# Two convolution layers with per-group normalisation, first-layer weights generated from parameters

A Trainium2 kernel in raw Bass, and a series of changes to it. Each change is traced through the code, then its result is given.

Images are held in SBUF by pairs, two pairs to a quad, and each quad passes through two normalised convolutions. The scalar engine forms channel sums, applies the normalisation and makes the high halves of streams and weights; the vector engine does the row transforms, low halves, small statistics and output combination. The tensor engine runs eight products per quad for layer 1 and four per pair for layer 2, and reduces the statistics into PSUM bank 7, in the order listed in `READS`. Every engine has its own instruction stream, and counted semaphores such as `conv_mm`, `s_done`, `stat_mm` and `stat_read` order them. `MARK` records `dve_w` counts while the vector block is built, and blocks built later wait on those counts.

## The inputs

The reference program's inputs, by name, type and shape:

~~~text
x: float32 [16, 32, 48, 48]
L0_conv_weight: float32 [32, 32, 3]
L0_conv_bias: float32 [32]
L1_conv_weight: float32 [32, 32, 5, 5]
~~~

## The kernel

This version passes the check below. Parts that the changes do not touch are left out, as marked.

~~~python
from contextlib import ExitStack
import numpy as np
import concourse.bass as bass
from concourse import mybir
ALU = mybir.AluOpType
ACT = mybir.ActivationFunctionType
AX_X = mybir.AxisListType.X
F32 = mybir.dt.float32
F16 = mybir.dt.float16
BF16 = mybir.dt.bfloat16
I32 = mybir.dt.int32
P = 128
B, C, H, W = 16, 32, 48, 48
RB = P // C
T = H // RB
IMG = 2
NP = B // IMG
NQ = NP // 2
QI = 2 * IMG
ROW = IMG * W
PAIR = T * ROW
GROUPS = 16
N_GROUP = (C // GROUPS) * H * W
# ... lines 24 to 27 left out
NE = KB1 * RB
NW2 = KB2 * RB
OUTN = 384
# ... lines 31 to 39 left out
X_SCALE = 64.0
W_SCALE = 4096.0
W2_SCALE = W_SCALE / P
UNIT = 1.0 / (X_SCALE * W_SCALE)
FIRST1 = (-2.0 / 9.0 * UNIT, UNIT / 180.0, UNIT / 180.0)
EVEN_ROWS = ((1.0, 1.0, 1.0), (1.0, 4.0, 16.0), (32.0, 8.0, 2.0))
ODD_ROWS = ((1.0, 1.0, 1.0), (2.0, 8.0, 32.0), (16.0, 4.0, 1.0))
OUT_FACTORS = (1 / 2, -1 / 2, 1.0, -1.0)
NF = len(OUT_FACTORS)
EPS = 1e-5
ROUND = 12582912.0
ROOT_BITS = float(0x5F3759DF + 6 * 2**23)
TWO_PI = 6.2831850
SMALL = 10
WARMING = 13
ZDMA = 6
BANKS1 = (0, 1, 2, 3, 4, 0, 1, 5)
BANKS2 = ((6, 2, 3, 0), (1, 4, 5, 6))
def table_constants():
# ... lines 59 to 64 left out
    fac = np.tile(np.array(OUT_FACTORS) / (X_SCALE * W_SCALE), (P, 1))
    return np.concatenate([yy, yy * yy, mask, gm, fac], axis=1).astype(np.float32)
def build(nc, x, w0, bias, w1, tables, out):
    with ExitStack() as ctx:
        def sb(name, shape, dt=F32):
            return ctx.enter_context(nc.sbuf_tensor(name, shape, dt))
        def sem(name):
            return ctx.enter_context(nc.semaphore(name))
        X = sb("X", [P, NP * PAIR])
        P1 = sb("P1", [P, NT1, ROWS1 * ROW])
        NZ, NPAD = (T + 1) * ROW, (T + 1) * ROW2
        work = sb("work", [P, 6 * K1 * P])
        Z = [work[:, b * NZ:(b + 1) * NZ] for b in range(2)]
# ... lines 78 to 80 left out
        SLOT = {1: 0, 2: 1, 3: 2, 4: 3, 5: 4, 6: 5}
# ... lines 82 to 113 left out
        def ca_rows(k):
            return ca[:, k - 1, :].rearrange("p (e o) -> p e o", o=C)
# ... lines 116 to 130 left out
        banks = ctx.enter_context(nc.psum_tensor("banks", [P, 8, 512], F32))
        STAT = {1: banks[:, 7, 0:2 * QI], 2: banks[:, 7, 2 * QI:4 * QI]}
        WMEAN = banks[:, 7, 4 * QI:4 * QI + 1]
        READS = ((1, 0), (1, 1), "mean", (1, 2), (2, 0), (1, 3), (2, 1), (2, 2), (2, 3))
# ... lines 135 to 170 left out
        def pair(n):
            return X[:, n * PAIR:(n + 1) * PAIR]
        def image(n, i):
            return pair(n).rearrange("p (t m x) -> p t m x", t=T, m=IMG)[:, :, i, :]
        def dram_rows(dram, n, i, k):
            return dram[n * IMG + i:n * IMG + i + 1].rearrange("m c (t k) x -> k (m c) t x", k=RB)[k]
        def rows(n, i, k):
            return image(n, i)[k * C:(k + 1) * C]
        def tiled1(v):
            return v.rearrange("p (t y) -> p t y", t=NT1)
        def d1(k):
            return P1[:, :, k * ROW:(k + 1) * ROW]
        def d1_two(k):
            return P1[:, :, k * ROW:(k + 2) * ROW]
        def part_two(k):
            return parts[k][:, :].rearrange("p (t y) -> p t y", t=NT1)
        def odd(k):
            return part_two(k)[:, :, 0:ROW]
        def even(k):
            return part_two(k)[:, :, ROW:2 * ROW]
        def s1_at(i):
            return tiled1(s32_1[:, i, :])
        def out1(qd, k):
            return X[:, 2 * qd * PAIR:2 * (qd + 1) * PAIR].rearrange("p (t y) -> p t y", y=ROW)[:, k:k + 3 * M1 + 1:M1, :]
        def d2(n, k):
            return P2[n % 2].rearrange("p (r y) -> p r y", y=ROW2)[:, k:k + 3 * M2 + 1:M2, :]
        def out2(n, k):
            return pair(n).rearrange("p (t y) -> p t y", y=ROW)[:, k:k + 3 * M2 + 1:M2, :]
        def tiled2(v):
            return v.rearrange("p (t y) -> p t y", t=TILES2)
        def block1(b):
            return ker[:, :, b * P:(b + 1) * P]
        def slot(j):
            return work[:, SLOT[j] * K1 * P:(SLOT[j] + 1) * K1 * P].rearrange("p (k e) -> p k e", k=K1)
        def weight1(i):
            return block1(0) if i == 0 else block1(2) if i == 7 else slot(i)
        def per_output(v, n):
            return v[:, :].unsqueeze(1).to_broadcast([P, n, C])
        def per_row(v):
            return v.unsqueeze(2).to_broadcast([P, NE, C])
        def per_chan(v):
            return v.unsqueeze(1).to_broadcast([P, NE, C])
# ... lines 213 to 216 left out
        def w2_at(i):
            return g2t[:, i, :, :].rearrange("p j (e o) -> p j e o", o=C)
        def flat2(v):
            return v.rearrange("p j e -> p (j e)")
        PADDED2 = ((1, 1 + W, 1, 0, W, 1), (0, W2, W2 - 1, 1, 3, 1), (W + 1, W + 3, 1, W - 2, W - 4, -1))
        block = ctx.enter_context(nc.Block())
        def wait(eng, s, v):
            if v <= 0:
                return
            eng.wait_ge(s, v)
        MARK = {}
        @block.sync
        def _(sp):
            def load(n):
                for i in range(IMG):
                    for k in range(RB):
                        sp.dma_start(rows(n, i, k), dram_rows(x, n, i, k)).then_inc(x_loaded[n * IMG + i], 16)
            def shift(n):
                zf, src = Z[n % 2], pair(n)
                sp.wait_ge(out_done[1], 20 * (n // 2 + 1))
                wait(sp, norm_done[2], IMG * (n - 1))
                done = z_loaded[n % 2]
                sp.dma_start(zf[C:P, 0:PAIR], src[0:P - C, :]).then_inc(done, 16)
                sp.dma_start(zf[0:C, ROW:ROW + PAIR], src[P - C:P, :]).then_inc(done, 16)
                ends = ((0, 0, 1), (1, T, H - 2), (2, T, H - 3), (3, T, 2))
                for k, t, r in ends:
                    kr, tr = r % RB, r // RB
                    sp.dma_start(zf[k * C:(k + 1) * C, t * ROW:(t + 1) * ROW],
                                 src[kr * C:(kr + 1) * C, tr * ROW:(tr + 1) * ROW]).then_inc(done, 16)
            def store(n, last=False):
                sp.wait_ge(out_done[2], 5 * (n + 1))
                for i in range(IMG):
                    for k in range(RB // 2) if last else range(RB):
                        sp.dma_start(dram_rows(out, n, i, k), rows(n, i, k)).then_inc(stored, 16)
            for k in range(2):
                sp.dma_start(prm[k * C:(k + 1) * C], w0.rearrange("o c j -> c o j")).then_inc(prm_loaded, 16)
            load(0)
            load(1)
            sp.wait_ge(stage_zero, 1)
            for k in range(RB):
                sp.dma_start(stage[k * C:(k + 1) * C, :, k * K2:k * K2 + K2 * K2],
                             w1.rearrange("o c i j -> c o (i j)")).then_inc(stage_loaded, 16)
            for k in range(RB):
                sp.dma_start(bias_c[1][k * C:(k + 1) * C, :], bias.rearrange("(o i) -> o i", i=1)).then_inc(bias_loaded, 16)
            for n in range(2, NP):
                load(n)
            for qd in range(NQ):
                shift(2 * qd)
                shift(2 * qd + 1)
                if qd > 0:
                    store(2 * qd - 2)
                    store(2 * qd - 1)
            store(NP - 2)
            store(NP - 1, last=True)
            sp.wait_ge(stored, 16 * RB * IMG * NP)
        @block.vector
        def _(dve):
            count = [0]
            def done(ins):
                count[0] += 1
                ins.then_inc(dve_w, 1)
            def stage_end():
                dve.wait_ge(dve_w, count[0])
            tt, ts, stt = nc.vector.tensor_tensor, nc.vector.tensor_scalar, nc.vector.scalar_tensor_tensor
            def angles():
# ... lines 282 to 291 left out
            def covariance():
# ... lines 293 to 319 left out
                stage_end()
                MARK["quadratic"] = count[0]
            def exponents():
                mul = ALU.mult
# ... lines 324 to 329 left out
                stage_end()
                MARK["centre"] = count[0]
                btf = bt[:, :, :].rearrange("p e o -> p (e o)")
                taps = iter(range(1 - PAD1, K1))
                def next_exponent():
# ... lines 335 to 337 left out
                    if t < 0:
                        done(tt(ca_rows(-t), centre, per_chan(ak[:, -t - 1, :]), ALU.add))
                        MARK["offset", -t] = count[0]
                        return
                    if t == PAD1:
# ... lines 343 to 349 left out
                    if t % 3 == 2:
                        MARK["exponents", t // 3] = count[0]
                first_stats(next_exponent)
                for _ in range(K1):
                    next_exponent()
            def kernel_group(g):
                dve.wait_ge(exp_done, g + 1)
                at = slice(3 * g, 3 * g + 3)
                done(tt(slot(2)[:, at, :], block1(0)[:, at, :], block1(2)[:, at, :], ALU.add))
                stage_end()
                done(tt(slot(1)[:, at, :], slot(2)[:, at, :], block1(1)[:, at, :], ALU.add))
                stage_end()
                done(nc.vector.tensor_reduce(ksg[:, g, :], slot(1)[:, at, :].rearrange("p k (r o) -> p o (k r)", o=C), AX_X, ALU.add))
                stage_end()
                if g > 0:
# ... lines 365 to 371 left out
            def by_output(v):
                return v.rearrange("p k (r o) -> p k r o", o=C)
            def rs_for(taps):
                return rs[:, :].unsqueeze(1).unsqueeze(1).to_broadcast([P, taps, RB, C])
            def scaled(v, key, first=0, taps=K1):
                at = slice(first, first + taps)
                done(tt(by_output(v[:, at, :]), by_output(v[:, at, :]), rs_for(taps), ALU.mult))
                MARK[key] = count[0]
            def made(j, *args):
                done(stt(slot(j), *args))
                MARK["weights", j] = count[0]
            def low_kernel(k):
                i = S1[k]
                for g in range(G1) if k == 0 else (0,):
                    dve.wait_ge(wh1_done, G1 * k + g + 1 if k == 0 else G1 + k)
                    at = slice(3 * g, 3 * g + 3) if k == 0 else slice(0, K1)
                    tt(wl[1][:, i, :].rearrange("p (k e) -> p k e", k=K1)[:, at, :], weight1(i)[:, at, :],
                       wh[1][:, i, :].rearrange("p (k e) -> p k e", k=K1)[:, at, :], ALU.subtract).then_inc(wl1_done, 1)
            def layer2_largest():
                dve.wait_ge(stage_loaded, 16 * RB)
                done(nc.vector.tensor_reduce(wmax[:, :], stage[:, :, :].rearrange("p o e -> p (o e)"), AX_X, ALU.max,
                                             apply_absolute_value=True))
                MARK["largest2"] = count[0]
            def layer2_sums():
                dve.wait_ge(stage_loaded, 16 * RB)
                for i, op in ((1, ALU.add), (2, ALU.subtract)):
                    tt(w2_at(i), block2(0), block2(1), op).then_inc(sums2_ready, 1)
            def layer2_scale():
                dve.wait_ge(stat_mm, READS.index("mean") + 1)
                ts(wclamp[:, :], WMEAN, 1e-30, None, ALU.max).then_inc(stat_read, 1)
                dve.wait_ge(stat_read, READS.index("mean"))
                done(ts(wpow[:, :], wclamp[:, :].bitcast(I32), 0x7F800000, None, ALU.bitwise_and))
                stage_end()
                done(ts(winv[:, :], wpow[:, :], -1.0, float(0x7F000000), ALU.mult, ALU.add))
                done(ts(osc2[:, :], factor_t, wpow[:, :].bitcast(F32), W_SCALE / W2_SCALE, ALU.mult, ALU.mult))
                stage_end()
                done(ts(wsc[:, :], winv[:, :].bitcast(F32), W2_SCALE, None, ALU.mult))
                stage_end()
                MARK["scale2"] = count[0]
            def low_layer2():
                dve.wait_ge(sums2_ready, 2)
                dve.wait_ge(ends2_ready, 2)
                for k, i in enumerate(S2):
                    dve.wait_ge(wh2_done, k + 1)
                    stt(wl[2][:, i, :], flat2(g2t[:, i, :, :]), wsc[:, 0:1], wh[2][:, i, :], ALU.mult,
                        ALU.subtract).then_inc(wl2_done, 1)
            def first_stats(fill):
                mean, ex2 = mom[1][:, 0, :], mom[1][:, 1, :]
                steps = [0]
                def landed(ins):
                    steps[0] += 1
                    ins.then_inc(first_step_done, 1)
                    fill()
                    dve.wait_ge(first_step_done, steps[0])
                dve.wait_ge(stat_mm, 1)
                landed(nc.vector.tensor_copy(mom[1][:, :, :].rearrange("p a b -> p (a b)"), STAT[1]))
                landed(stt(msq[1][:, :], mean, -1.0, mean, ALU.mult, ALU.mult))
                landed(tt(var[1][:, :], ex2, msq[1][:, :], ALU.add))
                landed(ts(vare[1][:, :], var[1][:, :], 0.0, EPS, ALU.max, ALU.add))
                landed(ts(rcp[1][:, :].bitcast(I32), vare[1][:, :].bitcast(I32), -0.5, ROOT_BITS, ALU.mult, ALU.add))
                for _ in range(3):
                    landed(stt(msq[1][:, :], vare[1][:, :], -0.5 / (X_SCALE * X_SCALE), rcp[1][:, :], ALU.mult, ALU.mult))
                    landed(tt(var[1][:, :], msq[1][:, :], rcp[1][:, :], ALU.mult))
                    landed(stt(rcp[1][:, :], var[1][:, :], 1.5, rcp[1][:, :], ALU.add, ALU.mult))
                nc.vector.tensor_copy(gsc[1][:, :], rcp[1][:, :]).then_inc(small[1], SMALL - 1)
                stt(gof[1][:, :], mean, -1.0, rcp[1][:, :], ALU.mult, ALU.mult).then_inc(small[1], 1)
            def small_stats(c, n):
                at = READS.index((c, n)) + 1
                dve.wait_ge(stat_mm, at)
                wait(dve, norm_done[c], QI * n)
                nc.vector.tensor_copy(mom[c][:, :, :].rearrange("p a b -> p (a b)"), STAT[c]).then_inc(stat_read, 1)
                mean, ex2 = mom[c][:, 0, :], mom[c][:, 1, :]
                dve.wait_ge(stat_read, at - 1)
                at = SMALL * n
                stt(msq[c][:, :], mean, -1.0, mean, ALU.mult, ALU.mult).then_inc(small[c], 2)
                dve.wait_ge(small[c], at + 2)
                tt(var[c][:, :], ex2, msq[c][:, :], ALU.add).then_inc(small[c], 1)
                dve.wait_ge(small[c], at + 3)
                ts(vare[c][:, :], var[c][:, :], 0.0, EPS, ALU.max, ALU.add).then_inc(small[c], 1)
                dve.wait_ge(std_done[c], n + 1 if c == 2 else n)
                nc.vector.reciprocal(rcp[c][:, :], std[c][:, :]).then_inc(small[c], 1)
                dve.wait_ge(small[c], at + 5)
                stt(msq[c][:, :], vare[c][:, :], 1.0 / (X_SCALE * X_SCALE), rcp[c][:, :], ALU.mult, ALU.mult).then_inc(small[c], 1)
                dve.wait_ge(small[c], at + 6)
                tt(var[c][:, :], msq[c][:, :], rcp[c][:, :], ALU.mult).then_inc(small[c], 1)
                dve.wait_ge(small[c], at + 7)
                ts(msq[c][:, :], var[c][:, :], -0.5, 1.5, ALU.mult, ALU.add).then_inc(small[c], 1)
                dve.wait_ge(small[c], at + 8)
                tt(gsc[c][:, :], msq[c][:, :], rcp[c][:, :], ALU.mult).then_inc(small[c], 1)
                dve.wait_ge(small[c], at + 9)
                stt(gof[c][:, :], mean, -1.0, gsc[c][:, :], ALU.mult, ALU.mult).then_inc(small[c], 1)
            def part(ins):
                ins.then_inc(parts_done, 1)
            def parts_at(qd, v):
                dve.wait_ge(parts_done, 8 * qd + v)
            def outer_sum1(qd):
                dve.wait_ge(norm_done[1], QI * (qd + 1))
                wait(dve, s_done[1], 8 * qd)
                part(tt(part_two("U"), d1_two(1), d1_two(5), ALU.add))
            def near1(qd):
# ... lines 472 to 477 left out
            def stream1(qd, i):
                wait(dve, hi_done[1], 8 * qd)
                wait(dve, lo_done[1], 8 * qd)
                if i in (1, 2):
                    parts_at(qd, 3)
                    ins = tt(s1_at(i), even("U"), odd("U"), ALU.add if i == 1 else ALU.subtract)
                elif i == 0:
                    parts_at(qd, 5)
                    ins = stt(s1_at(0), even("A"), -5.25, s1_at(0), ALU.mult, ALU.add)
                elif i == 7:
                    parts_at(qd, 6)
                    ins = stt(s1_at(7), odd("B"), -5.25, s1_at(7), ALU.mult, ALU.add)
                elif i in (3, 4):
                    parts_at(qd, 7)
                    ins = stt(s1_at(i), even("U"), 0.5, odd("U"), ALU.mult, ALU.add if i == 3 else ALU.subtract)
                else:
                    parts_at(qd, 8)
                    ins = stt(s1_at(i), odd("A"), 0.5 if i == 5 else -0.5, even("A"), ALU.mult, ALU.add)
                ins.then_inc(s_done[1], 1)
            def ends1(qd):
                wait(dve, hi_done[1], 8 * qd)
                wait(dve, lo_done[1], 8 * qd)
                part(tt(s1_at(0), d1(0), d1(6), ALU.subtract))
                part(tt(s1_at(7), d1(7), d1(1), ALU.subtract))
# ... lines 502 to 508 left out
            def low_half(c, n, k):
                i = (S1 if c == 1 else S2)[k]
                per = 8 if c == 1 else 4
                dve.wait_ge(hi_done[c], per * n + k + 1)
                src = s32_1[:, i, :] if c == 1 else s32_2[:, i, :]
                tt(lo[c][:, i, :], src, hi[c][:, i, :], ALU.subtract).then_inc(lo_done[c], 1)
            def streams2(n):
                dve.wait_ge(norm_done[2], IMG * (n + 1))
                wait(dve, hi_done[2], 4 * n)
                wait(dve, lo_done[2], 4 * n)
                tt(tiled2(s32_2[:, 1, :]), d2(n, 1), d2(n, 2), ALU.add).then_inc(s_done[2], 1)
                tt(tiled2(s32_2[:, 2, :]), d2(n, 2), d2(n, 1), ALU.subtract).then_inc(s_done[2], 1)
                tt(tiled2(s32_2[:, 0, :]), d2(n, 0), d2(n, 2), ALU.subtract).then_inc(s_done[2], 1)
                tt(tiled2(s32_2[:, 3, :]), d2(n, 1), d2(n, 3), ALU.subtract).then_inc(s_done[2], 1)
# ... lines 523 to 526 left out
            def middle1(qd, g):
                k, f = (1, 5, 7)[g], FIRST1[g]
                dve.wait_ge(conv_mm[1], 8 * qd + k + 1)
                dve.wait_ge(m_read[1], 3 * qd + g + 1)
                wait(dve, out_done[1], 20 * qd + (0, 8, 14)[g])
                stt(ps[1][:, :], product1(k), f, mb[1][:, :], ALU.mult, ALU.add).then_inc(mid_done[1], 1)
                stt(pd[1][:, :], product1(k), -f, mb[1][:, :], ALU.mult, ALU.add).then_inc(mid_done[1], 1)
            def rows1(qd, g):
                for which, src, factors in ((0, ps, EVEN_ROWS), (1, pd, ODD_ROWS)):
                    dve.wait_ge(mid_done[1], 6 * qd + 2 * g + which + 1)
                    for i in range(3):
                        k = 2 * i + which
                        if g > 0:
                            dve.wait_ge(out_done[1], 20 * qd + 8 if g == 1 else 20 * qd + 8 + 3 * which + i + 1)
                        stt(out1(qd, k), tiled1(src[1][:, :]), factors[g][i], out1(qd, k), ALU.mult, ALU.add).then_inc(out_done[1], 1)
            def end1(qd, k):
                row = 0 if k == 2 else M1 - 1
                dve.wait_ge(conv_mm[1], 8 * qd + k + 1)
                dve.wait_ge(out_done[1], 20 * qd + 6)
                stt(out1(qd, row), tiled1(product1(k)), UNIT, out1(qd, row), ALU.mult, ALU.add).then_inc(out_done[1], 1)
            def middle2(n):
                dve.wait_ge(conv_mm[2], 4 * n + 2)
                dve.wait_ge(m_read[2], n + 1)
                wait(dve, out_done[2], 5 * n)
                stt(ps[2][:, :], product2(n, 1), osc2[:, 0:1], mb[2][:, :], ALU.mult, ALU.add).then_inc(mid_done[2], 1)
                stt(pd[2][:, :], product2(n, 1), osc2[:, 1:2], mb[2][:, :], ALU.mult, ALU.add).then_inc(mid_done[2], 1)
# ... lines 553 to 556 left out
            def end2(n, k):
# ... lines 558 to 560 left out
                stt(out2(n, row), tiled2(product2(n, k)), osc2[:, k:k + 1], out2(n, row), ALU.mult, ALU.add).then_inc(out_done[2], 1)
            def streams1_near(qd):
                outer_sum1(qd)
                near1(qd)
                inner1(qd)
                far1(qd)
                stream1(qd, 1)
                stream1(qd, 2)
            def streams1_far(qd):
                ends1(qd)
                stream1(qd, 0)
                stream1(qd, 7)
                wide1(qd)
                for i in (3, 4, 5, 6):
                    stream1(qd, i)
            def low_halves(c, n, ks):
                for k in ks:
                    low_half(c, n, k)
            def first_quad():
# ... lines 580 to 606 left out
                scaled(block1(2), ("weights", 7))
                low_kernel(2)
                low_half(1, 0, 3)
                stage_end()
                done(stt(slot(4), block1(2), 4.0, block1(0), ALU.mult, ALU.add))
                stage_end()
                stream1(0, 3)
                stream1(0, 4)
                made(3, block1(1), 2.0, slot(4), ALU.mult, ALU.add)
                low_kernel(3)
                stage_end()
                made(4, block1(1), -2.0, slot(4), ALU.mult, ALU.add)
                low_half(1, 0, 4)
                low_kernel(4)
                low_half(1, 0, 5)
                stream1(0, 5)
                stream1(0, 6)
                done(stt(slot(6), block1(0), 4.0, block1(2), ALU.mult, ALU.add))
                low_kernel(5)
                middle1(0, 0)
                small_stats(1, 1)
                stage_end()
                made(5, block1(1), 2.0, slot(6), ALU.mult, ALU.add)
                low_half(1, 0, 6)
                stage_end()
                made(6, block1(1), -2.0, slot(6), ALU.mult, ALU.add)
                low_kernel(6)
                low_half(1, 0, 7)
                low_kernel(7)
                rows1(0, 0)
                end1(0, 2)
                end1(0, 3)
                streams1_near(1)
                low_halves(1, 1, range(2))
                middle1(0, 1)
                rows1(0, 1)
                layer2_largest()
                streams1_far(1)
                low_halves(1, 1, range(2, 4))
                middle1(0, 2)
                rows1(0, 2)
                low_halves(1, 1, range(4, 8))
                layer2_sums()
            def second_quad():
                layer2_scale()
                middle1(1, 0)
                rows1(1, 0)
                small_stats(1, 2)
                end1(1, 2)
                end1(1, 3)
                small_stats(2, 0)
                low_layer2()
                streams1_near(2)
                low_halves(1, 2, range(2))
                streams2(0)
                low_halves(2, 0, range(4))
                middle1(1, 1)
                rows1(1, 1)
                streams2(1)
                streams1_far(2)
                low_halves(1, 2, range(2, 6))
                middle1(1, 2)
                rows1(1, 2)
                low_halves(1, 2, range(6, 8))
            def evict2(n):
                middle2(n)
                rows2(n)
                end2(n, 2)
                end2(n, 3)
# ... lines 676 to 678 left out
            def step(qd):
# ... lines 680 to 684 left out
                if qd + 1 < NQ:
                    small_stats(1, qd + 1)
                small_stats(2, qd - 1)
                evict2(2 * qd - 3)
                streams2(2 * qd - 2)
# ... lines 690 to 694 left out
                if qd + 1 < NQ:
                    streams1_near(qd + 1)
                    low_halves(1, qd + 1, range(2))
                middle1(qd, 1)
# ... lines 699 to 707 left out
            def last_steps():
# ... lines 709 to 713 left out
                end2(n, 3)
                small_stats(2, NQ - 1)
                middle2(n + 1)
                rows2(n + 1)
# ... lines 718 to 723 left out
                rows2(n + 2)
                low_halves(2, n + 3, range(4))
                end2(n + 2, 2)
                end2(n + 2, 3)
                evict2(n + 3)
            first_quad()
            second_quad()
            for qd in range(2, NQ):
                step(qd)
            last_steps()
        @block.scalar
        def _(act):
            for k in range(2, RB):
                act.dma_start(prm[k * C:(k + 1) * C], w0.rearrange("o c j -> c o j")).then_inc(prm_loaded, 16)
            act.dma_start(tab[:, :], tables).then_inc(tab_loaded, 16)
            def channel_sums(c, qd, images=range(QI)):
                if c == 2:
                    act.wait_ge(out_done[1], 20 * (qd + 1))
                if qd > 0:
                    act.wait_ge(stat_mm, READS.index((c, qd - 1)) + 1)
                waste = junk[:, c - 1, :].rearrange("p (t x) -> p t x", t=T)
                count = 2 * images[0]
                for i in images:
                    n, m = 2 * qd + i // IMG, i % IMG
                    if c == 1:
                        act.wait_ge(x_loaded[n * IMG + m], 16 * RB)
                    for kind, function in ((0, ACT.Identity), (1, ACT.Square)):
                        wait(act, sums_done[c], 2 * QI * qd + count)
                        col = QI * kind + i
                        nc.scalar.activation(waste, image(n, m), function,
                                             accum_out=sums[c][:, col:col + 1]).then_inc(sums_done[c], 1)
                        count += 1
            def standard_deviation(c, qd):
                act.wait_ge(small[c], SMALL * qd + 4)
                nc.scalar.activation(std[c][:, :], vare[c][:, :], ACT.Sqrt,
                                     scale=1.0 / (X_SCALE * X_SCALE)).then_inc(std_done[c], 1)
            def normalise1(qd):
                act.wait_ge(small[1], SMALL * (qd + 1))
                wait(act, s_done[1], 8 * qd)
                act.wait_ge(pads_zero, 2)
                for i in range(QI):
                    h, m = i // IMG, i % IMG
                    for t in range(TILES1):
                        dst = P1[:, TILES1 * h + t, :].rearrange("p (r m x) -> p r m x", m=IMG, x=W)[:, 1 - t:ROWS1 - t, m, :]
                        src = image(2 * qd + h, m)[:, (M1 - 1) * t:(M1 - 1) * t + ROWS1 - 1, :]
                        ins = nc.scalar.activation(dst, src, ACT.Identity, bias=gof[1][:, i:i + 1], scale=gsc[1][:, i:i + 1])
                    ins.then_inc(norm_done[1], 1)
            def normalise2(n):
                qd = n // 2
                act.wait_ge(small[2], SMALL * (qd + 1))
                act.wait_ge(z_loaded[n % 2], ZDMA * 16 * (n // 2 + 1))
                wait(act, s_done[2], 4 * (n - 1))
                for m in range(IMG):
                    i = (n % 2) * IMG + m
                    src = Z[n % 2].rearrange("p (t m x) -> p t m x", m=IMG, x=W)[:, :, m, :]
                    dst = P2[n % 2].rearrange("p (t m x) -> p t m x", m=IMG, x=W2)[:, :, m, :]
                    for d0, d1_, ds_, s0, s1, ss in PADDED2:
                        ins = nc.scalar.activation(dst[:, :, d0:d1_:ds_], src[:, :, s0:s1:ss], ACT.Identity,
                                                   bias=gof[2][:, i:i + 1], scale=gsc[2][:, i:i + 1])
                    ins.then_inc(norm_done[2], 1)
            def high_half(c, n, k):
                i = (S1 if c == 1 else S2)[k]
                per = 8 if c == 1 else 4
                act.wait_ge(s_done[c], per * n + k + 1)
                wait(act, conv_mm[c], per * (n - 1) + k + 1)
                src = s32_1[:, i, :] if c == 1 else s32_2[:, i, :]
                nc.scalar.copy(hi[c][:, i, :], src).then_inc(hi_done[c], 1)
            def high_halves(c, n, ks):
                for k in ks:
                    high_half(c, n, k)
            def read_m1(qd, g):
                k = (0, 4, 6)[g]
                act.wait_ge(conv_mm[1], 8 * qd + k + 1)
                wait(act, mid_done[1], 6 * qd + 2 * g)
                src = banks[:, BANKS1[k], 0:OUTN]
                nc.scalar.activation(mb[1][:, :], src, ACT.Identity, bias=bias_c[1 if g == 0 else 2][:, 0:1],
                                     scale=FIRST1[g]).then_inc(m_read[1], 1)
            def read_m2(n):
                act.wait_ge(conv_mm[2], 4 * n + 1)
                wait(act, mid_done[2], 2 * n)
                nc.scalar.activation(mb[2][:, :], banks[:, BANKS2[n % 2][0], 0:OUTN], ACT.Identity,
                                     bias=bias_c[2][:, 0:1], scale=osc2[:, 0:1]).then_inc(m_read[2], 1)
            def high_kernel(k):
                i = S1[k]
                dst = wh[1][:, i, :].rearrange("p (k e) -> p k e", k=K1)
                if k == 0:
                    for g in range(G1):
                        act.wait_ge(dve_w, MARK["weights1", g])
                        at = slice(3 * g, 3 * g + 3)
                        nc.scalar.copy(dst[:, at, :], weight1(i)[:, at, :]).then_inc(wh1_done, 1)
                else:
                    act.wait_ge(dve_w, MARK["weights", i])
                    nc.scalar.copy(dst, weight1(i)).then_inc(wh1_done, 1)
            def high_layer2():
                act.wait_ge(stage_loaded, 16 * RB)
                for b in range(KB2):
                    nc.scalar.copy(w2_at(3 * b), block2(b)).then_inc(ends2_ready, 1)
                act.wait_ge(dve_w, MARK["scale2"])
                act.wait_ge(sums2_ready, 2)
                act.wait_ge(ends2_ready, 2)
                for i in S2:
                    nc.scalar.mul(wh[2][:, i, :], flat2(g2t[:, i, :, :]), wsc[:, 0:1]).then_inc(wh2_done, 1)
            act.wait_ge(dve_w, MARK["angle"])
            nc.scalar.activation(sc[:, :, :], frac[:, :, :], ACT.Sin, scale=TWO_PI).then_inc(sin_done, 1)
            channel_sums(1, 0)
            act.wait_ge(consts_set, 1)
            nc.scalar.activation(warm[:, :], bias_c[2][:, :], ACT.Exp)
            for g in range(G1):
                act.wait_ge(dve_w, MARK["exponents", g])
                nc.scalar.activation(ker[:, 3 * g:3 * g + 3, :], arg[:, 3 * g:3 * g + 3, :], ACT.Exp).then_inc(exp_done, 1)
            normalise1(0)
            high_half(1, 0, 0)
            high_kernel(0)
            high_half(1, 0, 1)
            high_kernel(1)
            channel_sums(1, 1, range(1))
            high_half(1, 0, 2)
            high_half(1, 0, 3)
            high_kernel(2)
            channel_sums(1, 1, range(1, 2))
            high_kernel(3)
            channel_sums(1, 1, range(2, 4))
            act.wait_ge(bias_loaded, 16 * RB)
            read_m1(0, 0)
            high_half(1, 0, 4)
            high_kernel(4)
            high_half(1, 0, 5)
            high_half(1, 0, 6)
            high_kernel(5)
            standard_deviation(1, 1)
            normalise1(1)
            high_half(1, 0, 7)
            high_kernel(6)
            high_kernel(7)
            high_halves(1, 1, range(2))
            read_m1(0, 1)
            channel_sums(1, 2)
            high_halves(1, 1, range(2, 4))
            read_m1(0, 2)
            high_halves(1, 1, range(4, 8))
            read_m1(1, 0)
            standard_deviation(1, 2)
            channel_sums(2, 0)
            high_layer2()
            standard_deviation(2, 0)
            normalise1(2)
            normalise2(0)
            high_halves(1, 2, range(2))
            high_halves(2, 0, range(4))
            read_m1(1, 1)
            normalise2(1)
            channel_sums(1, 3)
            read_m1(1, 2)
            high_halves(1, 2, range(2, 8))
            for qd in range(2, NQ):
                read_m2(2 * qd - 4)
                high_halves(2, 2 * qd - 3, range(4))
                channel_sums(2, qd - 1)
                if qd + 1 < NQ:
                    standard_deviation(1, qd + 1)
                standard_deviation(2, qd - 1)
                read_m2(2 * qd - 3)
                normalise2(2 * qd - 2)
                if qd + 1 < NQ:
                    normalise1(qd + 1)
                high_halves(2, 2 * qd - 2, range(4))
                read_m1(qd, 0)
                normalise2(2 * qd - 1)
                if qd + 1 < NQ:
                    high_halves(1, qd + 1, range(2))
                read_m1(qd, 1)
                if qd + 1 < NQ:
                    high_halves(1, qd + 1, range(2, 6))
                read_m1(qd, 2)
                if qd + 1 < NQ:
                    high_halves(1, qd + 1, range(6, 8))
            n = 2 * NQ - 4
            read_m2(n)
            high_halves(2, n + 1, range(4))
            channel_sums(2, NQ - 1)
            standard_deviation(2, NQ - 1)
            read_m2(n + 1)
            normalise2(n + 2)
            high_halves(2, n + 2, range(4))
            normalise2(n + 3)
            read_m2(n + 2)
            high_halves(2, n + 3, range(4))
            read_m2(n + 3)
            act.wait_ge(out_done[2], 5 * NP)
# ... lines 913 to 916 left out
        def _(pool):
            nc.gpsimd.memset(stage[:, :, :], 0.0).then_inc(stage_zero, 1)
            for h in range(2):
                nc.gpsimd.memset(P1[:, TILES1 * h, 0:ROW], 0.0)
                nc.gpsimd.memset(P1[:, TILES1 * h + 1, (ROWS1 - 1) * ROW:], 0.0).then_inc(pads_zero, 1)
            nc.gpsimd.memset(bias_c[2][:, :], 0.0).then_inc(consts_set, 1)
            nc.gpsimd.memset(ones[:, :], 1.0 / P).then_inc(ones_set, 1)
            tt = nc.gpsimd.tensor_tensor
            pool.wait_ge(tab_loaded, 16)
            pool.wait_ge(dve_w, MARK["quadratic"])
            tt(bt[:, :, :], per_row(yy_t), per_chan(q[:, 14, :]), ALU.mult).then_inc(exponents_pool, 1)
            pool.wait_ge(dve_w, MARK["centre"])
            tt(ca_rows(4), centre, per_chan(ak[:, 3, :]), ALU.add).then_inc(exponents_pool, 1)
        @block.tensor
        def _(pe):
            def bank7(key):
                at = READS.index(key)
                if at > 0:
                    pe.wait_ge(first_step_done, 1)
                wait(pe, stat_read, at - 1)
            def stats(c, qd):
                pe.wait_ge(sums_done[c], 2 * QI * (qd + 1))
                bank7((c, qd))
                nc.tensor.matmul(STAT[c], group_t, sums[c][:, :], start=True, stop=True).then_inc(stat_mm, 1)
            def weight_mean():
                pe.wait_ge(ones_set, 1)
                pe.wait_ge(dve_w, MARK["largest2"])
                bank7("mean")
                nc.tensor.matmul(WMEAN, ones[:, :], wmax[:, :], start=True, stop=True).then_inc(stat_mm, 1)
            def conv1(qd, k):
                i = S1[k]
                dst = banks[:, BANKS1[k], 0:OUTN].rearrange("p (r x) -> p r x", x=W)
                taps = (PAD1,) + tuple(t for t in range(K1) if t != PAD1)
                if qd == 0 and k == 0:
                    taps = (PAD1, 3, 5) + (0, 1, 2) + (6, 7, 8)
                first = (1, 0, 2)
                for part, (wbuf, xbuf) in enumerate(((wh, hi), (wh, lo), (wl, hi))):
                    if part == 0:
                        pe.wait_ge(hi_done[1], 8 * qd + k + 1)
                    if part == 1:
                        pe.wait_ge(lo_done[1], 8 * qd + k + 1)
                    for at, t in enumerate(taps):
                        if qd == 0 and part != 1 and (at % 3 == 0 if k == 0 else at == 0):
                            done = wh1_done if part == 0 else wl1_done
                            pe.wait_ge(done, (GROUP_NEED[at // 3]) if k == 0 else G1 + k)
                        dx = t - PAD1
                        o0, o1 = max(0, -dx), W - max(0, dx)
                        src = xbuf[1][:, i, :].rearrange("p (r x) -> p r x", x=W)
                        ins = nc.tensor.matmul(dst[:, :, o0:o1], wbuf[1][:, i, t * P:(t + 1) * P], src[:, :, o0 + dx:o1 + dx],
                                               start=(part == 0 and at == 0), stop=(part == 2 and at == K1 - 1))
                ins.then_inc(conv_mm[1], 1)
            GROUP_NEED = (2, 2, 3)
            def conv2(n, k):
                i = S2[k]
                dst = banks[:, BANKS2[n % 2][k], 0:OUTN].rearrange("p (r x) -> p r x", x=W)
                for part, (wbuf, xbuf) in enumerate(((wh, hi), (wh, lo), (wl, hi))):
                    if part == 0:
                        pe.wait_ge(hi_done[2], 4 * n + k + 1)
                    if part == 1:
                        pe.wait_ge(lo_done[2], 4 * n + k + 1)
                    src = xbuf[2][:, i, :].rearrange("p (r x) -> p r x", x=W2)
                    for t in range(K2):
# ... lines 979 to 989 left out
            def layer1(qd, k):
                bank = BANKS1[k]
                if bank in held:
                    pe.wait_ge(*held[bank])
                conv1(qd, k)
                held[bank] = READ1[k](qd)
            def layer2(n, k):
                bank = BANKS2[n % 2][k]
                if bank in held:
                    pe.wait_ge(*held[bank])
                if n == 0:
                    pe.wait_ge(wh2_done, k + 1)
                    pe.wait_ge(wl2_done, k + 1)
                conv2(n, k)
                held[bank] = READ2[k](n)
            pe.wait_ge(tab_loaded, 16)
            stats(1, 0)
            pe.wait_ge(exp_done, G1)
            for _ in range(WARMING):
                nc.tensor.matmul(banks[:, 6, 0:P], group_t, group_t, start=True, stop=True)
            for k in range(8):
                layer1(0, k)
                if k == 3:
                    stats(1, 1)
            for k in range(8):
                layer1(1, k)
                if k == 0:
                    weight_mean()
                if k == 1:
                    stats(1, 2)
                if k == 3:
                    stats(2, 0)
            for qd in range(2, NQ):
                for k in range(4):
                    layer2(2 * qd - 4, k)
                if qd + 1 < NQ:
                    stats(1, qd + 1)
                stats(2, qd - 1)
                for k in range(4):
                    layer2(2 * qd - 3, k)
                for k in range(8):
                    layer1(qd, k)
            n = 2 * NQ - 4
            for k in range(4):
# ... lines 1034 to 1038 left out
def kernel(x, L0_conv_weight, L0_conv_bias, L1_conv_weight):
# ... lines 1040 to 1049 left out
    args = [nc.dram_tensor(f"in_{k}", a.shape, mybir.dt.from_np(a.dtype), kind="ExternalInput").ap()
            for k, a in arrays.items()]
    out = nc.dram_tensor("out", (B, C, H, W), F32, kind="ExternalOutput").ap()
# ... lines 1053 to 1056 left out
~~~

## The check

Each version is built for the chip and then run in the instruction-level simulator with its race detector on. The run must end, and the outputs must be finite and agree with the reference within bounds. A version can fail by a data race (a PSUM bank conflict among them), a semaphore race, a deadlock, NaN or inf, wrong values, a read of memory that it has not written, or a refusal by the build. The simulator fills memory that was never written with NaN and refuses most reads of bytes that still belong to an earlier tile.

## Change 1, to the kernel above

~~~diff
--- before.py
+++ after.py
@@ -399,7 +399,7 @@
             def layer2_scale():
                 dve.wait_ge(stat_mm, READS.index("mean") + 1)
                 ts(wclamp[:, :], WMEAN, 1e-30, None, ALU.max).then_inc(stat_read, 1)
-                dve.wait_ge(stat_read, READS.index("mean"))
+                dve.wait_ge(stat_read, READS.index("mean") + 1)
                 done(ts(wpow[:, :], wclamp[:, :].bitcast(I32), 0x7F800000, None, ALU.bitwise_and))
                 stage_end()
                 done(ts(winv[:, :], wpow[:, :], -1.0, float(0x7F000000), ALU.mult, ALU.add))
@@ -441,7 +441,7 @@
                 wait(dve, norm_done[c], QI * n)
                 nc.vector.tensor_copy(mom[c][:, :, :].rearrange("p a b -> p (a b)"), STAT[c]).then_inc(stat_read, 1)
                 mean, ex2 = mom[c][:, 0, :], mom[c][:, 1, :]
-                dve.wait_ge(stat_read, at - 1)
+                dve.wait_ge(stat_read, at)
                 at = SMALL * n
                 stt(msq[c][:, :], mean, -1.0, mean, ALU.mult, ALU.mult).then_inc(small[c], 2)
                 dve.wait_ge(small[c], at + 2)
@@ -619,12 +619,12 @@
                 low_half(1, 0, 4)
                 low_kernel(4)
                 low_half(1, 0, 5)
+                small_stats(1, 1)
                 stream1(0, 5)
                 stream1(0, 6)
                 done(stt(slot(6), block1(0), 4.0, block1(2), ALU.mult, ALU.add))
                 low_kernel(5)
                 middle1(0, 0)
-                small_stats(1, 1)
                 stage_end()
                 made(5, block1(1), 2.0, slot(6), ALU.mult, ALU.add)
                 low_half(1, 0, 6)
@@ -633,14 +633,16 @@
                 low_kernel(6)
                 low_half(1, 0, 7)
                 low_kernel(7)
+                layer2_largest()
                 rows1(0, 0)
+                streams1_near(1)
+                layer2_scale()
                 end1(0, 2)
                 end1(0, 3)
-                streams1_near(1)
+                layer2_sums()
                 low_halves(1, 1, range(2))
                 middle1(0, 1)
                 rows1(0, 1)
-                layer2_largest()
                 streams1_far(1)
                 low_halves(1, 1, range(2, 4))
                 middle1(0, 2)
@@ -736,14 +738,14 @@
             for k in range(2, RB):
                 act.dma_start(prm[k * C:(k + 1) * C], w0.rearrange("o c j -> c o j")).then_inc(prm_loaded, 16)
             act.dma_start(tab[:, :], tables).then_inc(tab_loaded, 16)
-            def channel_sums(c, qd, images=range(QI)):
+            def channel_sums(c, qd):
                 if c == 2:
                     act.wait_ge(out_done[1], 20 * (qd + 1))
                 if qd > 0:
                     act.wait_ge(stat_mm, READS.index((c, qd - 1)) + 1)
                 waste = junk[:, c - 1, :].rearrange("p (t x) -> p t x", t=T)
-                count = 2 * images[0]
-                for i in images:
+                count = 0
+                for i in range(QI):
                     n, m = 2 * qd + i // IMG, i % IMG
                     if c == 1:
                         act.wait_ge(x_loaded[n * IMG + m], 16 * RB)
@@ -836,31 +838,29 @@
             high_kernel(0)
             high_half(1, 0, 1)
             high_kernel(1)
-            channel_sums(1, 1, range(1))
             high_half(1, 0, 2)
             high_half(1, 0, 3)
             high_kernel(2)
-            channel_sums(1, 1, range(1, 2))
             high_kernel(3)
-            channel_sums(1, 1, range(2, 4))
+            channel_sums(1, 1)
             act.wait_ge(bias_loaded, 16 * RB)
             read_m1(0, 0)
             high_half(1, 0, 4)
             high_kernel(4)
             high_half(1, 0, 5)
+            standard_deviation(1, 1)
             high_half(1, 0, 6)
             high_kernel(5)
-            standard_deviation(1, 1)
             normalise1(1)
             high_half(1, 0, 7)
             high_kernel(6)
             high_kernel(7)
             high_halves(1, 1, range(2))
+            high_layer2()
             read_m1(0, 1)
             channel_sums(1, 2)
-            high_halves(1, 1, range(2, 4))
             read_m1(0, 2)
-            high_halves(1, 1, range(4, 8))
+            high_halves(1, 1, range(2, 8))
             read_m1(1, 0)
             standard_deviation(1, 2)
             channel_sums(2, 0)
@@ -1009,13 +1009,13 @@
                 nc.tensor.matmul(banks[:, 6, 0:P], group_t, group_t, start=True, stop=True)
             for k in range(8):
                 layer1(0, k)
-                if k == 3:
+                if k == 4:
                     stats(1, 1)
+                if k == 6:
+                    weight_mean()
             for k in range(8):
                 layer1(1, k)
                 if k == 0:
-                    weight_mean()
-                if k == 1:
                     stats(1, 2)
                 if k == 3:
                     stats(2, 0)
~~~

The change raises the `stat_read` thresholds in `layer2_scale` and `small_stats` by one and moves layer-2 weight preparation and several statistics steps earlier on three engines. Two things are to be checked: whether `high_layer2` can get `MARK["scale2"]` and `sums2_ready` before the vector engine waits on `read_m1(0, 1)`, and whether the `stat_read` increments issued before each raised wait reach its threshold.

`layer2_scale()` now stands in `first_quad` and still opens `second_quad`. Each call sets `MARK["scale2"] = count[0]` while the vector block is built, so `high_layer2` waits for the second call's `dve_w` count. The early `high_layer2()` precedes `read_m1(0, 1)`, and the vector engine reaches `second_quad` only past `middle1(0, 1)`, which needs `m_read[1]` at 2 from that read. This is a circle, but it lies further along both streams than the next fault.

`first_stats` reads `STAT[1]` for `(1, 0)` and increments `first_step_done`, not `stat_read`. The copy in `small_stats(1, 1)` is therefore the first increment and brings `stat_read` to 1. The raised wait asks for `READS.index((1, 1)) + 1`, which is 2.

The next increment is in `layer2_scale`, later in the same vector stream, so the vector engine waits for itself. `small[1]` stays at 10, `standard_deviation(1, 1)` needs 14, and `high_kernel(5)` behind it never runs. `conv1(0, 5)` lacks its weights and `shift(0)` never sees `out_done[1]` at 20.

Verdict: it deadlocks.

Result: the version deadlocked.

~~~text
DeadlockException: Deadlock detected!
simulate(): machine quiescent with 43 timeline(s) still parked — deadlock:
  core 0 I-128: parked on SemWait { wait: SyncWait { sync_type: semaphore, id: 151, ant_name: Some("out1_done"), wait_mode: sem_ge_imm, wait_value: Some(20), wait_reg: None }, receive_overhead_ns: 0 }
  core 0 I-1422: parked on SemWait { wait: SyncWait { sync_type: semaphore, id: 131, ant_name: Some("small1"), wait_mode: sem_ge_imm, wait_value: Some(14), wait_reg: None }, receive_overhead_ns: 8 }
  core 0 I-1424: parked on DeviceAcquire { device: Engine { engine: Activation, component: WAIT_STAGE }, role: OTHER, parts: DeviceParts { mask: 65535, mode: 0 } }
  core 0 I-1426: parked on DeviceAcquire { device: Engine { engine: Activation, component: WAIT_STAGE }, role: OTHER, parts: DeviceParts { mask: 65535, mode: 0 } }
[cut]
~~~

## Change 2, to the kernel above

~~~diff
--- before.py
+++ after.py
@@ -836,13 +836,11 @@
             high_kernel(0)
             high_half(1, 0, 1)
             high_kernel(1)
-            channel_sums(1, 1, range(1))
             high_half(1, 0, 2)
             high_half(1, 0, 3)
             high_kernel(2)
-            channel_sums(1, 1, range(1, 2))
             high_kernel(3)
-            channel_sums(1, 1, range(2, 4))
+            channel_sums(1, 1)
             act.wait_ge(bias_loaded, 16 * RB)
             read_m1(0, 0)
             high_half(1, 0, 4)
~~~

The change merges the three partial calls of `channel_sums` for quad 1 into one full call after `high_kernel(3)`. Two things are to be checked: whether the single call issues the same `sums[1]` columns with matching `sums_done[1]` thresholds, and whether nothing the scalar engine awaits ahead of that call depends, through `stats(1, 1)`, on those sums.

The three partial calls covered `range(1)`, `range(1, 2)` and `range(2, 4)`, with `count` starting at 0, 2 and 4. The single call walks `i` from 0 to 3 with `count` from 0. Its eight activations write the same columns `QI * kind + i` and wait for `sums_done[1]` at 8 through 15, each on the one before. The wait for `stat_mm` at 1 still keeps the columns until `stats(1, 0)` has read them.

`stats(1, 1)` waits for `sums_done[1]` at 16, and the eighth activation stood after `high_kernel(3)` already. Ahead of the call stand `high_half(1, 0, 2)` and `high_half(1, 0, 3)`, which wait for `s_done[1]` at 3 and 4; their `conv_mm[1]` values are negative and skipped.

`high_kernel(2)` and `high_kernel(3)` wait on `dve_w`. The vector engine needs them in `low_kernel(2)` and `low_kernel(3)`, before `small_stats(1, 1)`. That reader follows `middle1(0, 0)`, which needs `read_m1(0, 0)`, issued after the sums. No wait ahead of the call leads back to `stats(1, 1)`.

Verdict: it passes the check.

Result: the version passed the check.

## Change 3, to the kernel above

~~~diff
--- before.py
+++ after.py
@@ -1009,13 +1009,13 @@
                 nc.tensor.matmul(banks[:, 6, 0:P], group_t, group_t, start=True, stop=True)
             for k in range(8):
                 layer1(0, k)
-                if k == 3:
+                if k == 4:
                     stats(1, 1)
+                if k == 6:
+                    weight_mean()
             for k in range(8):
                 layer1(1, k)
                 if k == 0:
-                    weight_mean()
-                if k == 1:
                     stats(1, 2)
                 if k == 3:
                     stats(2, 0)
~~~

The change issues `stats(1, 1)` one layer-1 product later, and `weight_mean` and `stats(1, 2)` earlier, on the tensor engine. Two things are to be checked: whether the vector engine can reach `layer2_largest` without the product of `layer1(0, 7)`, and whether the `stat_read` waits in `bank7` keep every bank 7 write behind the preceding read in `READS` order.

`weight_mean` waits on `dve_w` for `MARK["largest2"]` and now stands ahead of `layer1(0, 7)`. In `first_quad`, `layer2_largest()` follows `middle1(0, 1)`, which asks for `conv_mm[1]` at 6 and `m_read[1]` at 2. `read_m1(0, 1)` asks for 5, the two `end1` calls for 3 and 4, and `high_halves(1, 1, range(2))` for 1 and 2. These are products of `layer1(0, 5)` and earlier, so the eighth is not needed.

In `bank7`, `(1, 1)` waits for `first_step_done` at 1, the copy of `(1, 0)`. Then `"mean"` waits for `stat_read` at 1 from `small_stats(1, 1)`, `(1, 2)` for 2 from `layer2_scale`, and `(2, 0)` for 3 from `small_stats(1, 2)`. Matmuls and reads both keep the order of `READS`.

`low_kernel(4)` and `low_half(1, 0, 4)` precede `small_stats(1, 1)`, so `layer1(0, 4)` can run first. `stats(1, 2)` holds back `layer1(1, 1)` until `layer2_scale`, whose path asks for `conv_mm[1]` at most at 8, and `layer1(0, 7)` supplies that.

Verdict: it passes the check.

Result: the version passed the check.

## Change 4, on top of change 3

~~~diff
--- before.py
+++ after.py
@@ -619,12 +619,12 @@
                 low_half(1, 0, 4)
                 low_kernel(4)
                 low_half(1, 0, 5)
+                small_stats(1, 1)
                 stream1(0, 5)
                 stream1(0, 6)
                 done(stt(slot(6), block1(0), 4.0, block1(2), ALU.mult, ALU.add))
                 low_kernel(5)
                 middle1(0, 0)
-                small_stats(1, 1)
                 stage_end()
                 made(5, block1(1), 2.0, slot(6), ALU.mult, ALU.add)
                 low_half(1, 0, 6)
@@ -633,29 +633,29 @@
                 low_kernel(6)
                 low_half(1, 0, 7)
                 low_kernel(7)
+                layer2_largest()
                 rows1(0, 0)
+                streams1_near(1)
+                layer2_scale()
                 end1(0, 2)
                 end1(0, 3)
-                streams1_near(1)
+                layer2_sums()
                 low_halves(1, 1, range(2))
                 middle1(0, 1)
                 rows1(0, 1)
-                layer2_largest()
                 streams1_far(1)
                 low_halves(1, 1, range(2, 4))
                 middle1(0, 2)
                 rows1(0, 2)
                 low_halves(1, 1, range(4, 8))
-                layer2_sums()
             def second_quad():
-                layer2_scale()
+                low_layer2()
                 middle1(1, 0)
                 rows1(1, 0)
                 small_stats(1, 2)
                 end1(1, 2)
+                small_stats(2, 0)
                 end1(1, 3)
-                small_stats(2, 0)
-                low_layer2()
                 streams1_near(2)
                 low_halves(1, 2, range(2))
                 streams2(0)
@@ -736,14 +736,14 @@
             for k in range(2, RB):
                 act.dma_start(prm[k * C:(k + 1) * C], w0.rearrange("o c j -> c o j")).then_inc(prm_loaded, 16)
             act.dma_start(tab[:, :], tables).then_inc(tab_loaded, 16)
-            def channel_sums(c, qd, images=range(QI)):
+            def channel_sums(c, qd):
                 if c == 2:
                     act.wait_ge(out_done[1], 20 * (qd + 1))
                 if qd > 0:
                     act.wait_ge(stat_mm, READS.index((c, qd - 1)) + 1)
                 waste = junk[:, c - 1, :].rearrange("p (t x) -> p t x", t=T)
-                count = 2 * images[0]
-                for i in images:
+                count = 0
+                for i in range(QI):
                     n, m = 2 * qd + i // IMG, i % IMG
                     if c == 1:
                         act.wait_ge(x_loaded[n * IMG + m], 16 * RB)
@@ -836,35 +836,32 @@
             high_kernel(0)
             high_half(1, 0, 1)
             high_kernel(1)
-            channel_sums(1, 1, range(1))
             high_half(1, 0, 2)
             high_half(1, 0, 3)
             high_kernel(2)
-            channel_sums(1, 1, range(1, 2))
             high_kernel(3)
-            channel_sums(1, 1, range(2, 4))
+            channel_sums(1, 1)
             act.wait_ge(bias_loaded, 16 * RB)
             read_m1(0, 0)
             high_half(1, 0, 4)
             high_kernel(4)
             high_half(1, 0, 5)
+            standard_deviation(1, 1)
             high_half(1, 0, 6)
             high_kernel(5)
-            standard_deviation(1, 1)
             normalise1(1)
             high_half(1, 0, 7)
             high_kernel(6)
             high_kernel(7)
             high_halves(1, 1, range(2))
+            high_layer2()
             read_m1(0, 1)
             channel_sums(1, 2)
-            high_halves(1, 1, range(2, 4))
             read_m1(0, 2)
-            high_halves(1, 1, range(4, 8))
+            high_halves(1, 1, range(2, 8))
             read_m1(1, 0)
             standard_deviation(1, 2)
             channel_sums(2, 0)
-            high_layer2()
             standard_deviation(2, 0)
             normalise1(2)
             normalise2(0)
~~~

The change moves `small_stats(1, 1)`, `standard_deviation(1, 1)` and layer-2 weight preparation earlier and issues the sums of quad 1 in one call. Two things are to be checked: whether all that `stats(1, 1)` and `standard_deviation(1, 1)` await is issued before `small_stats(1, 1)` blocks, and whether `high_layer2` gets `MARK["scale2"]` and `sums2_ready` without needing the later `read_m1(0, 1)`.

Ahead of `small_stats(1, 1)` the vector stream holds `stream1(0, 4)`, `low_half(1, 0, 4)`, `low_kernel(4)` and `low_half(1, 0, 5)`. Of the eight streams of quad 0 only `stream1(0, 5)` and `stream1(0, 6)` follow it, so `s_done[1]` reaches 6. On the scalar engine `high_half(1, 0, 5)` needs that 6 and precedes `standard_deviation(1, 1)`; `high_half(1, 0, 6)`, which needs 7, follows. `stats(1, 1)` needs `layer1(0, 4)` and `sums_done[1]` at 16, and `channel_sums(1, 1)` precedes `read_m1(0, 0)`. `small_stats` raises `small[1]` from 10 to 14 before waiting for `std_done[1]` at 1, so both sides are served.

`layer2_scale()` and `layer2_sums()` are each called once, before `middle1(0, 1)` asks for `m_read[1]` at 2. `streams1_near(1)` ahead of them needs `norm_done[1]` at 8 and `hi_done[1]` at 8; `normalise1(1)` and `high_half(1, 0, 7)` precede `high_layer2()`. `layer2_largest()` precedes `layer2_scale()`, and `weight_mean` follows `layer1(0, 6)`, whose low parts precede `layer2_largest()`. `high_layer2` is therefore released, and `read_m1(0, 1)` follows it. `read_m1(0, 2)`, now ahead of `high_halves(1, 1, range(2, 8))`, asks for `conv_mm[1]` at 7 and `mid_done[1]` at 4; `layer1(0, 6)` and `middle1(0, 1)` supply these without `low_halves(1, 1, range(2, 4))`, which comes later on the vector engine.

Verdict: it passes the check.

Result: the version passed the check.

## Change 5, on top of change 4

~~~diff
--- before.py
+++ after.py
@@ -399,7 +399,7 @@
             def layer2_scale():
                 dve.wait_ge(stat_mm, READS.index("mean") + 1)
                 ts(wclamp[:, :], WMEAN, 1e-30, None, ALU.max).then_inc(stat_read, 1)
-                dve.wait_ge(stat_read, READS.index("mean"))
+                dve.wait_ge(stat_read, READS.index("mean") + 1)
                 done(ts(wpow[:, :], wclamp[:, :].bitcast(I32), 0x7F800000, None, ALU.bitwise_and))
                 stage_end()
                 done(ts(winv[:, :], wpow[:, :], -1.0, float(0x7F000000), ALU.mult, ALU.add))
@@ -441,7 +441,7 @@
                 wait(dve, norm_done[c], QI * n)
                 nc.vector.tensor_copy(mom[c][:, :, :].rearrange("p a b -> p (a b)"), STAT[c]).then_inc(stat_read, 1)
                 mean, ex2 = mom[c][:, 0, :], mom[c][:, 1, :]
-                dve.wait_ge(stat_read, at - 1)
+                dve.wait_ge(stat_read, at)
                 at = SMALL * n
                 stt(msq[c][:, :], mean, -1.0, mean, ALU.mult, ALU.mult).then_inc(small[c], 2)
                 dve.wait_ge(small[c], at + 2)
@@ -928,9 +928,7 @@
         def _(pe):
             def bank7(key):
                 at = READS.index(key)
-                if at > 0:
-                    pe.wait_ge(first_step_done, 1)
-                wait(pe, stat_read, at - 1)
+                wait(pe, stat_read, at)
             def stats(c, qd):
                 pe.wait_ge(sums_done[c], 2 * QI * (qd + 1))
                 bank7((c, qd))
~~~

The change raises the `stat_read` thresholds in `layer2_scale`, `small_stats` and `bank7` by one and drops the `first_step_done` wait from `bank7`. Two things are to be checked: whether each `stat_read` count that `bank7` awaits comes only from reads of earlier matmuls, and whether the increments issued before each raised vector-engine wait reach its threshold.

`first_stats` copies `STAT[1]` for `(1, 0)` and increments `first_step_done`; it leaves `stat_read` at 0. The first instruction to increment `stat_read` is the copy in `small_stats(1, 1)`. `READS.index((1, 1))` is 1, so `bank7((1, 1))` now asks for `stat_read` at 1, where the version it starts from asked for `first_step_done` at 1 and no `stat_read`.

That copy stands behind `dve.wait_ge(stat_mm, at)` with `at` equal to 2. `stats(1, 0)` has brought `stat_mm` to 1, and the second increment is the matmul of `stats(1, 1)`, which stands behind `bank7`. The tensor engine waits for the read of a result that it has not yet produced. `small[1]` stays at 10, so `standard_deviation(1, 1)` waits for 14, and `shift(0)` waits for `out_done[1]` at 20.

The raised vector waits fail too: `small_stats(1, 1)` asks for 2 where its own copy gives 1, and `layer2_scale` asks for 3 where its read gives 2. Both stand behind the `stat_mm` wait, so the circle through `bank7` is met first.

Verdict: it deadlocks.

Result: the version deadlocked.

~~~text
DeadlockException: Deadlock detected!
simulate(): machine quiescent with 12 timeline(s) still parked — deadlock:
  Core 0: DVE waits for PE, PE waits for DVE.
  Core 0: DVE is stuck at I-450 (EventSemaphore, just before kernel.py:442): stat_mm (Sem129) is 1 and must be >= 2. PE I-2076 (Matmult, kernel.py:935) would add 1, but PE is stuck at it; 7 more instructions would add to it.
  Core 0: PE is stuck at I-2076 (Matmult, kernel.py:935): stat_read (Sem130) is 0 and must be >= 1. DVE I-451 (TensorCopy, kernel.py:442) would add 1, but comes 1 instruction after I-450, where DVE is stuck; 7 more instructions would add to it.
[cut]
~~~

## Change 6, on top of change 4

~~~diff
--- before.py
+++ after.py
@@ -654,8 +654,9 @@
                 rows1(1, 0)
                 small_stats(1, 2)
                 end1(1, 2)
+                end1(1, 3)
                 small_stats(2, 0)
-                end1(1, 3)
+                low_layer2()
                 streams1_near(2)
                 low_halves(1, 2, range(2))
                 streams2(0)
@@ -736,14 +737,14 @@
             for k in range(2, RB):
                 act.dma_start(prm[k * C:(k + 1) * C], w0.rearrange("o c j -> c o j")).then_inc(prm_loaded, 16)
             act.dma_start(tab[:, :], tables).then_inc(tab_loaded, 16)
-            def channel_sums(c, qd):
+            def channel_sums(c, qd, images=range(QI)):
                 if c == 2:
                     act.wait_ge(out_done[1], 20 * (qd + 1))
                 if qd > 0:
                     act.wait_ge(stat_mm, READS.index((c, qd - 1)) + 1)
                 waste = junk[:, c - 1, :].rearrange("p (t x) -> p t x", t=T)
-                count = 0
-                for i in range(QI):
+                count = 2 * images[0]
+                for i in images:
                     n, m = 2 * qd + i // IMG, i % IMG
                     if c == 1:
                         act.wait_ge(x_loaded[n * IMG + m], 16 * RB)
~~~

The change puts `end1(1, 3)` before `small_stats(2, 0)`, adds a `low_layer2()` call after it while the one opening `second_quad` stays, and restores the `images` parameter of `channel_sums`. Two things are to be checked: whether `g2t`, `wsc` and `wh[2]` still hold the same values at the added call, and whether its writes of `wl[2]` finish before any `conv2` reads them.

`layer2_sums` and `high_layer2` write `g2t`, `layer2_scale` writes `wsc`, and `high_layer2` writes `wh[2]`; all are issued before `read_m1(0, 1)` or `middle1(0, 1)`. Between the two `low_layer2()` calls the vector engine runs `middle1`, `rows1`, `small_stats` and `end1`, which write `ps`, `pd`, output rows and statistics. After `high_layer2()` the scalar engine writes `mb`, `junk`, `sums`, `hi`, `std`, `P1` and `P2`. The added call repeats the same arithmetic on the same operands, and its waits, at most 4 on `wh2_done`, are already met.

The first call brings `wl2_done` to 4, so the waits in `layer2` do not cover the second set of writes. `conv2(0, k)` reads `wl` only in its third part, after waiting for `lo_done[2]` at `k + 1`. `low_half(2, 0, k)` gives that count and stands behind the added call, with `streams1_near(2)` and `streams2(0)` between. The vector queue is strict FIFO, so the `lo_done[2]` increment of `low_half(2, 0, k)` comes after the added call's writes. `low_half(2, 0, k)` also waits for `hi_done[2]`, which the scalar engine gives after `streams2(0)` has raised `s_done[2]`. The rewritten values are also the same as those already in `wl[2]`.

`end1(1, 3)` needs `layer1(1, 3)`, which also precedes `stats(2, 0)`; default `images` starts `count` at 0.

Verdict: it passes the check.

Result: the version passed the check.
